# Graph network forward pass with convolution, layer norm and edge attention

A Trainium2 kernel in raw Bass, and a series of changes to it. Each change is traced through the code, then its result is given.

The kernel runs a graph network over 26 tiles of 128 nodes: a graph convolution, a layer norm, the `Q`, `K`, `V` and `SKIP` projections with edge attention, and two further projections. The pool engine gathers node rows into `ring`, the vector engine builds masks, and the tensor engine sums the rows of each `ring` slot into PSUM. In the `Q` phase `pipeline` staggers steps over 13 tile pairs. The vector engine forms sums, means and `shift`, and the scalar engine squares, roots and writes normalised tiles into the two halves of `stage`. The tensor engine transposes and projects those tiles while the pool engine copies them into `feat`. Counting semaphores such as `staged`, `turned`, `xT_ready`, `projected`, `evacuated` and `kept` order the engines, and starting increments of 2 stand for free halves.

## The inputs

The reference program's inputs, by name, type and shape:

~~~text
x: float32 [3125, 256]
src: int32 [50000]
dst: int32 [50000]
L0_gnn_W: float32 [256, 256]
L0_gnn_b: float32 [256]
L1_gnn_Wq: float32 [256, 256]
L1_gnn_bq: float32 [256]
L1_gnn_Wk: float32 [256, 256]
L1_gnn_bk: float32 [256]
L1_gnn_Wv: float32 [256, 256]
L1_gnn_bv: float32 [256]
L1_gnn_Wskip: float32 [256, 256]
L1_gnn_bskip: float32 [256]
L1_gnn_Wgate: float32 [1, 768]
L1_gnn_bgate: float32 [1]
L1_gnn_ln_w: float32 [256]
L1_gnn_ln_b: float32 [256]
L1_gnn_prelu_a: float32 []
L2_gnn_weight: float32 [256, 256]
L2_gnn_attn_l: float32 [4, 64]
L2_gnn_attn_r: float32 [4, 64]
L3_gnn_W1: float32 [256, 256]
L3_gnn_b1: float32 [256]
L3_gnn_W2: float32 [256, 256]
L3_gnn_b2: float32 [256]
~~~

## The kernel

This version passes the check below. Parts that the changes do not touch are left out, as marked.

~~~python
from contextlib import ExitStack
import concourse.bass as bass
from concourse import mybir
F32 = mybir.dt.float32
BF16 = mybir.dt.bfloat16
I32 = mybir.dt.int32
ALU = mybir.AluOpType
ACT = mybir.ActivationFunctionType
X_AXIS = mybir.AxisListType.X
P = 128
N = 3125
E = 50000
D = 256
H = 4
HD = D // H
NT = 26
USED = -(-N // P)
TAIL = N - (USED - 1) * P
ROWS = 392
FULL_ROWS = E // P
PAD_ROW = ROWS - 1
PAD_DST = 1 << 20
NW = 416
WG = 104
GRP = 8
RING = 2 * GRP
ITER = NW // RING
AW = D + 2 * H
BIG = 1.0e30
EPS = 1e-5
NPAIR = NT // 2
TABLES = 4
SW = D + 1
def ds(at, count):
    return slice(at, at + count) if isinstance(at, int) else bass.ds(at, count)
def pipeline(engine, steps):
    lead, lag = max(a for a, _ in steps), min(a for a, _ in steps)
    def peeled(rounds):
        for i in rounds:
            for ahead, step in steps:
                if 0 <= i + ahead < NPAIR:
                    step(i + ahead)
    peeled(range(-lead, -lag))
    with engine.Fori(0, NPAIR - lead + lag) as i:
        for ahead, step in steps:
            step(i + (ahead - lag))
    peeled(range(NPAIR - lead, NPAIR - lag))
def gnn_kernel(nc, x, edges, edges_t, w_all, w_l2, bias, attn, wgate, scalars, out):
    ctx = ExitStack()
    with ctx:
        def sb(name, shape, dt=F32):
            return ctx.enter_context(nc.sbuf_tensor(name, shape, dt))
        def sem(name):
            return ctx.enter_context(nc.semaphore(name))
        def table(name, width):
            return nc.dram_tensor(name, [NT * P, width], F32).ap()
        y0_table = table("y0_table", D)
        q_table = table("q_table", D)
        v_table = table("v_table", D)
        l2_table = table("l2_table", AW)
        al_table = table("al_table", H)
        sums = [nc.dram_tensor(f"sums{n}", [NT * P + P, SW], F32).ap() for n in range(TABLES)]
        edge_rows = nc.dram_tensor("edge_rows", [ROWS, 2 * P], I32).ap()
        src_rows = nc.dram_tensor("src_rows", [NW, P], F32).ap()
        feat = sb("feat", [P, NT, D])
        acc = [sb(f"acc{n}", [P, NT, AW]) for n in range(2)]
        aux = sb("aux", [P, NT, D])
        ring = sb("ring", [P, RING, D + H])
        mask = sb("mask", [P, 2, GRP, P])
        maskT = sb("maskT", [P, GRP, P])
        pairs = sb("pairs", [P, 2 * GRP * P])
        w_sb = sb("w_sb", [P, 2, 7 * D])
        w2_sb = sb("w2_sb", [P, 2, AW])
        bias_bc = sb("bias_bc", [P, 9 * D])
        wgate_bc = sb("wgate_bc", [P, 3 * D])
# ... lines 76 to 114 left out
        stats = sb("stats", [P, NT, 6])
        mv = sb("mv", [P, NT, 2])
        sd = sb("sd", [P, NT])
        rstd = sb("rstd", [P, NT])
        less_mean = sb("less_mean", [P, NT])
        feature_sums = sb("feature_sums", [P, 2])
        square_sums = sb("square_sums", [P, 2])
        shift = sb("shift", [P, NT])
        small = sb("small", [P, 4, NT])
        ral = sb("ral", [P, NT, H])
# ... lines 125 to 132 left out
        def within(tensor, at, shape, dt=F32):
            words = 1
            for n in shape[1:]:
                words *= n
            flat = tensor[:] if len(tensor.shape) == 2 else tensor[:].rearrange("p t f -> p (t f)")
            flat = flat[0:shape[0], at:at + words]
            flat = flat if dt == F32 else flat.bitcast(dt)
            names = "xyz"[:len(shape) - 1]
            sizes = dict(zip(names, shape[1:]))
            sizes.pop(names[0])
            return flat.rearrange(f"p ({' '.join(names)}) -> p {' '.join(names)}", **sizes) if len(names) > 1 else flat
        NB = NW // 32
        runs_i = within(pairs, 0, [ROWS // 4, 8 * P + 2], I32)
        runs_f = within(pairs, 8 * P + 2, [ROWS // 4, 4 * P + 1])
        falls = within(acc[0], 0, [ROWS // 4, 4 * P])
        row_i = within(acc[1], 0, [P, 2 * P], I32)
# ... lines 149 to 188 left out
        tmp64 = within(acc[0], 0, [P, NT, HD])
        prod = within(pairs, 0, [P, 2, 2 * D])
        same = within(pairs, 0, [P, GRP, P])
        earlier = within(pairs, GRP * P, [P, GRP, P])
        src_row = within(w_sb, 0, [P, 2, GRP, P])
        srcf = within(w_sb, 2 * GRP * P, [P, NW + GRP])
        before_tri = within(w_sb, 2 * GRP * P + NW + GRP, [P, P])
        zeros = within(maskT, 0, [P, SW])
        ps = ctx.enter_context(nc.psum_tensor("ps", [P, 8, 512], F32))
# ... lines 198 to 235 left out
        merged, relued, summed_up = sem("merged"), sem("relued"), sem("summed_up")
        mean_made, squared, sd_made = sem("mean_made"), sem("squared"), sem("sd_made")
        rstd_made, scale_made, kept = sem("rstd_made"), sem("scale_made"), sem("kept")
        block_turned, block_out = sem("block_turned"), sem("block_out")
        AGG0, SCORE, ATT, SPREAD = range(4)
        mask_ready = [sem(f"mask_ready{n}") for n in range(4)]
        summed = {n: sem(f"summed{n}") for n in (AGG0, ATT)}
        added = {n: sem(f"added{n}") for n in (AGG0, ATT)}
        maskT_full = {n: sem(f"maskT_full{n}") for n in (SCORE, SPREAD)}
        maskT_ready = {n: sem(f"maskT_ready{n}") for n in (SCORE, SPREAD)}
        prod_ready = sem("prod_ready")
        k_ready, scored = sem("k_ready"), sem("scored")
        ev_ready = sem("ev_ready")
        same_made, idx_steps = sem("same_made"), sem("idx_steps")
        same_ready, dup_full, idx_ready = sem("same_ready"), sem("dup_full"), sem("idx_ready")
        row_full, row_out, group_in = sem("row_full"), sem("row_out"), sem("group_in")
        chunk_used, tri_ready, srcf_ready = sem("chunk_used"), sem("tri_ready"), sem("srcf_ready")
        XW, Q, K, V, SKIP, L2P, L3P = range(7)
        NGRP = NW // GRP
        GATHERS = [AGG0, SCORE, ATT]
        squares = within(pairs, 2 * D, [P, 2, D])
        HALF = NT // 2
        def one(t, tile):
            return t[:, ds(tile, 1), 0:D].rearrange("p a b -> p (a b)")
        def two(t, p, width=D):
            return t[:, ds(p * 2, 2), 0:width]
        def part(n):
            return acc[n // 2][:, (n % 2) * HALF:(n % 2 + 1) * HALF, :]
        block = ctx.enter_context(nc.Block())
        @block.sync
        def _(sp):
            sp.dma_start(edge_cols, edges_t).then_inc(in_edges, 16)
            sp.dma_start(feat[:, 0:USED - 1, :],
                         x[0:(USED - 1) * P, :].rearrange("(t p) f -> p t f", p=P)).then_inc(in_x, 16)
            sp.wait_ge(runs_cleared, 1)
            sp.dma_start(runs_i[:, 0:8 * P], edges.rearrange("(p r) e -> p (r e)", r=4)).then_inc(in_runs, 16)
            with nc.allow_non_contiguous_dma(reason="97 edges, once"):
                sp.dma_start(runs_i[0:ROWS // 4 - 1, 8 * P:], edges[4:ROWS, 0:2].rearrange("(p r) e -> p r e", r=4)
                             [:, 0, :]).then_inc(in_runs, 16)
            sp.dma_start(edge_rows, edges).then_inc(rows_copied, 16)
            sp.wait_ge(x_tail, 1)
            sp.dma_start(feat[0:TAIL, USED - 1, :], x[(USED - 1) * P:N, :]).then_inc(in_x, 16)
            sp.dma_start(w_sb[:], w_all.rearrange("(k p) n -> p k n", p=P)).then_inc(in_w, 16)
            sp.dma_start(w2_sb[:, :, 0:D], w_l2.rearrange("(k p) n -> p k n", p=P)).then_inc(in_w, 16)
            sp.dma_start(bias_bc[:], bias.partition_broadcast(P)).then_inc(in_w, 16)
            sp.dma_start(attn_bc.rearrange("p a b -> p (a b)"), attn.partition_broadcast(P)).then_inc(in_w, 16)
            sp.dma_start(wgate_bc[:], wgate.partition_broadcast(P)).then_inc(in_w, 16)
            sp.dma_start(scal_bc[:], scalars.partition_broadcast(P)).then_inc(in_w, 16)
            def store(table_ap, src, done):
                sp.dma_start(table_ap.rearrange("(t p) f -> p t f", p=P), src).then_inc(done, 16)
            sp.wait_ge(zeros_ready, 1)
            for t in sums:
# ... lines 288 to 293 left out
                def load_row(row):
                    sp.dma_start(row_i, edges[row, :].rearrange("r e -> (r e)").partition_broadcast(P)
                                 ).then_inc(row_loaded, 16)
# ... lines 297 to 304 left out
            store(y0_table, aux[:], y0_stored)
            with sp.Fori(0, NPAIR) as p:
                sp.wait_ge(evacuated, p * 2 + (Q * NT + 4))
                sp.dma_start(q_table.rearrange("(t p) f -> p t f", p=P)[:, bass.ds(p * 2, 2), :],
# ... lines 309 to 315 left out
            with nc.allow_non_contiguous_dma(reason="16 bytes of each node, once"):
                store(al_table, acc[0][:, :, D + H:AW], l2_stored)
            def load_sources(start_row, half):
                sp.dma_start(src_row[:, half, :, :].rearrange("p w e -> p (w e)"),
                             src_rows[start_row, :].rearrange("w e -> (w e)").partition_broadcast(P)
                             ).then_inc(row_in[half], 16)
# ... lines 322 to 349 left out
        def _(pool):
# ... lines 351 to 377 left out
                def put_edges(n):
                    pool.sem_inc(pool_steps, 1)
                    pool.indirect_dma_start(out=edge_rows.rearrange("r (e s) -> (r e) s", s=2), in_=pair_i[0:n, :],
                                            out_offset=bass.IndirectOffsetOnAxis(ap=rank_i[0:n, :], axis=0),
                                            in_offset=None).then_inc(edge_put, 16)
# ... lines 383 to 392 left out
                                        ).then_inc(rows_got, 16)
            pool.wait_ge(meta_ready, 1)
            def gathers(loop, table_ap, free, per_group, later):
                before = GATHERS.index(loop) * NGRP
                with pool.Fori(0, ITER) as i:
                    for half in range(2):
                        pool.wait_ge(free, i * (2 * per_group) + (half * per_group + later))
                        pool.sem_inc(pool_steps, 1)
                        pool.tensor_copy(idx_stage[:, half, :],
                                         srcT[:, bass.ds(i * RING + half * GRP, GRP)]).then_inc(idx_staged, 1)
                        pool.wait_ge(idx_staged, i * 2 + (before + half + 1))
                        pool.sem_inc(pool_steps, 1)
                        for j in range(GRP):
                            slot = half * GRP + j
                            pool.indirect_dma_start(
                                out=ring[:, slot, 0:D], out_offset=None, in_=table_ap,
                                in_offset=bass.IndirectOffsetOnAxis(ap=idx_stage[:, half, j:j + 1], axis=0),
                            ).then_inc(got[slot], 16)
            pool.wait_ge(y0_stored, 16)
            gathers(AGG0, y0_table, summed[AGG0], GRP, GRP)
            pool.sem_inc(kept, 2)
            with pool.Fori(0, NPAIR) as p:
                for a in range(2):
                    pool.wait_ge(staged, p * 2 + (Q * NT + a + 1))
                    pool.tensor_copy(feat[:, bass.ds(p * 2 + a, 1), :].rearrange("p a b -> p (a b)"),
                                     stage[:, a, :]).then_inc(kept, 1)
            pool.wait_ge(q_stored, 16 * NPAIR)
            gathers(SCORE, q_table, scored, 4, 0)
            pool.wait_ge(scored, 4 + NW // 2)
            pool.wait_ge(v_stored, 16 * NT)
            gathers(ATT, v_table, summed[ATT], GRP, GRP)
            pool.wait_ge(l2_stored, 32)
            for t in range(USED):
                pool.indirect_dma_start(out=acc[1][:, t, :], out_offset=None, in_=l2_table,
                                        in_offset=bass.IndirectOffsetOnAxis(ap=l2_idx[:, 1, t:t + 1], axis=0),
                                        ).then_inc(l2_got, 16)
                pool.indirect_dma_start(out=ral[:, t, :], out_offset=None, in_=al_table,
                                        in_offset=bass.IndirectOffsetOnAxis(ap=l2_idx[:, 0, t:t + 1], axis=0),
                                        ).then_inc(l2_got, 16)
            pool.wait_ge(y3_ready, 1)
            pool.affine_select(out=before_tri, in_=ones[:], compare_op=ALU.is_gt, fill=0.0, base=0,
# ... lines 434 to 440 left out
                        slot = half * GRP + j
                        n = j % TABLES
                        pool.wait_ge(row_out, i * RING + (4 + slot + 1))
                        pool.sem_inc(pool_steps, 1)
                        pool.wait_ge(summed_in[n], i * (16 * RING // TABLES) + 16 * (slot // TABLES))
                        pool.sem_inc(pool_steps, 1)
                        pool.indirect_dma_start(
                            out=sums[n], in_=ring[:, slot, 0:SW], in_offset=None,
                            out_offset=bass.IndirectOffsetOnAxis(ap=idx_stage[:, half, j:j + 1], axis=0),
                            compute_op=ALU.add).then_inc(summed_in[n], 16)
                        if j == TABLES - 1:
                            pool.sem_inc(group_in, 1)
        @block.scalar
        def _(act):
            act.wait_ge(const_ready, 9)
            def turn_nodes(proj, features):
                base = proj * NT
                if features:
                    act.wait_ge(feat_ready, features)
                else:
                    act.wait_ge(kept, 2 + NT)
                with act.Fori(0, NPAIR) as i:
                    for a in range(2):
                        nc.scalar.copy(stage[:, a, :], feat[:, bass.ds(i * 2 + a, 1), :]
                                       .rearrange("p a b -> p (a b)")).then_inc(staged, 1)
                    for a in range(2):
                        act.wait_ge(turned, i * 2 + (base + a + 1))
                        act.wait_ge(projected, i * 2 + (base + a + 1))
                        nc.scalar.copy(xT[:, a, :, :].rearrange("p k n -> p (k n)"),
                                       ps[:, a, 0:2 * P]).then_inc(xT_ready, 1)
            def blocks_out(first, dst):
                for g in range(NB):
                    act.wait_ge(block_turned, first + g + 1)
                    src = ps[:, (first + g) % 2, 0:P]
                    if len(dst(g).shape) == 3:
                        src = src.rearrange("p (w h) -> p w h", h=H)
                    nc.scalar.copy(dst(g), src).then_inc(block_out, 1)
            def root(n):
                act.wait_ge(var_ready, n)
                nc.scalar.activation(sd[:], mv[:, :, 1], ACT.Sqrt, bias=eps_col[:, 0:1]).then_inc(rooted, 1)
            act.sem_inc(evacuated, 2)
            act.wait_ge(in_x, 32)
            with act.Fori(0, NPAIR) as i:
                for a in range(2):
                    nc.scalar.copy(stage[:, a, :], feat[:, bass.ds(i * 2 + a, 1), :]
                                   .rearrange("p a b -> p (a b)")).then_inc(staged, 1)
                for a in range(2):
                    act.wait_ge(turned, i * 2 + (a + 1))
                    act.wait_ge(projected, i * 2 + (a + 1))
                    nc.scalar.copy(xT[:, a, :, :].rearrange("p k n -> p (k n)"),
                                   ps[:, a, 0:2 * P]).then_inc(xT_ready, 1)
                for a in range(2):
                    act.wait_ge(projected, i * 2 + (a + 3))
                    nc.scalar.copy(aux[:, bass.ds(i * 2 + a, 1), :].rearrange("p a b -> p (a b)"),
                                   ps[:, 2 + a, 0:D]).then_inc(evacuated, 1)
            act.wait_ge(deg_ready, 1)
            nc.scalar.activation(dsq[:], deg[:], ACT.Sqrt, bias=ones[:, 0:1]).then_inc(deg_rooted, 1)
            act.wait_ge(dinv_ready, 1)
            act.wait_ge(evacuated, 2 + NT)
            for t in range(HALF, NT):
                nc.scalar.mul(aux[:, t, :], aux[:, t, :], dinv[:, t:t + 1]).then_inc(y0_ready, 1)
            blocks_out(0, lambda g: turnedT[:, g, :])
            def deviation(u, src):
                def step(p):
                    act.wait_ge(mean_made, p + (u * NPAIR + 1))
                    act.wait_ge(sd_made, p + u * NPAIR)
                    for a in range(2):
                        ins = nc.scalar.activation(squares[:, a, :], one(src, p * 2 + a), ACT.Square,
                                                   bias=less_mean[:, ds(p * 2 + a, 1)],
                                                   accum_out=square_sums[:, a:a + 1])
                    ins.then_inc(squared, 1)
                    act.wait_ge(squared, p + (u * NPAIR + 1))
                    nc.scalar.activation(sd[:, ds(p * 2, 2)], square_sums[:], ACT.Sqrt, scale=1.0 / D,
                                         bias=eps_col[:, 0:1]).then_inc(sd_made, 1)
                return step
            def normalise_to_stage(u, proj, src):
                def step(p):
                    act.wait_ge(scale_made, p + (u * NPAIR + 1))
                    for a in range(2):
                        act.wait_ge(turned, p * 2 + (proj * NT + a - 1))
                        act.wait_ge(kept, p * 2 + (u * NT + a + 1))
                        nc.scalar.activation(stage[:, a, :], one(src, p * 2 + a), ACT.Identity,
                                             scale=rstd[:, ds(p * 2 + a, 1)],
                                             bias=shift[:, ds(p * 2 + a, 1)]).then_inc(staged, 1)
                return step
            def turned_out(proj):
                def step(p):
                    for a in range(2):
                        act.wait_ge(turned, p * 2 + (proj * NT + a + 1))
                        act.wait_ge(projected, p * 2 + (proj * NT + a + 1))
                        nc.scalar.copy(xT[:, a, :, :].rearrange("p k n -> p (k n)"),
                                       ps[:, a, 0:2 * P]).then_inc(xT_ready, 1)
                return step
            pipeline(act, [(1, deviation(0, acc[0])), (0, normalise_to_stage(0, Q, acc[0])),
                           (-1, turned_out(Q))])
            turn_nodes(K, 0)
            act.sem_inc(maskT_ready[SCORE], 2)
            with act.Fori(0, ITER) as i:
                for side in range(2):
                    for half in range(2):
                        act.wait_ge(maskT_full[SCORE], i * 4 + (side * 2 + half + 1))
# ... lines 542 to 544 left out
                    if side == 0:
                        nc.scalar.copy(stage[:, 0, :], one(feat, i)).then_inc(staged, 1)
                    else:
                        act.wait_ge(turned, i + (V * NT + 1))
                        nc.scalar.copy(xT[:, 0, :, :].rearrange("p k n -> p (k n)"),
                                       ps[:, 6, 0:2 * P]).then_inc(xT_ready, 1)
                        act.wait_ge(projected, i + (V * NT + 3))
                        nc.scalar.copy(one(acc[1], i), ps[:, 7, 0:D]).then_inc(evacuated, 1)
            act.wait_ge(v_stored, 16 * NT)
            blocks_out(NB, lambda g: turnedT[:, g, :])
# ... lines 555 to 557 left out
            with act.Fori(0, NT) as t:
                nc.scalar.copy(stage[:, 0, :], one(feat, t)).then_inc(staged, 1)
                act.wait_ge(turned, t + (SKIP * NT + 1))
                nc.scalar.copy(xT[:, 0, :, :].rearrange("p k n -> p (k n)"),
                               ps[:, 0, 0:2 * P]).then_inc(xT_ready, 1)
                act.wait_ge(projected, t + (SKIP * NT + 3))
                nc.scalar.copy(one(aux, t), ps[:, 1, 0:D]).then_inc(evacuated, 1)
            act.wait_ge(logit_ready, 1)
            nc.scalar.activation(small[:, 2, :], small[:, 0, :], ACT.Sigmoid,
                                 bias=scal_bc[:, 1:2]).then_inc(gate_ready, 1)
            root(1)
            root(2)
            turn_nodes(L2P, 1)
            act.wait_ge(l2_logits, 1)
            nc.scalar.activation(alpha[:], ral[:], ACT.Exp).then_inc(l2_exps, 1)
# ... lines 573 to 590 left out
        def _(pe):
            pe.wait_ge(const_ready, 9)
            pe.wait_ge(ones_ready, 1)
            pe.sem_inc(projected, 2)
            def project(proj, w, c0, n):
                base = proj * NT
                with pe.Fori(0, NPAIR) as i:
                    for a in range(2):
                        pe.wait_ge(staged, i * 2 + (base + a + 1))
                        pe.transpose(ps[:, a, 0:P], stage[:, a, 0:P], ident[:])
                        pe.transpose(ps[:, a, P:2 * P], stage[:, a, P:2 * P], ident[:]).then_inc(turned, 1)
                    for a in range(2):
                        pe.wait_ge(xT_ready, i * 2 + (base + a + 1))
                        pe.wait_ge(evacuated, i * 2 + (base + a + 1))
                        pe.matmul(ps[:, 2 + a, 0:n], xT[:, a, 0, :], w[:, 0, c0:c0 + n], start=True, stop=False)
                        pe.matmul(ps[:, 2 + a, 0:n], xT[:, a, 1, :], w[:, 1, c0:c0 + n],
                                  start=False, stop=True).then_inc(projected, 1)
            def turn_blocks(first, src):
                for g in range(NB):
                    if first + g >= 2:
                        pe.wait_ge(block_out, first + g - 1)
                    pe.transpose(ps[:, (first + g) % 2, 0:P], src(g), ident[:]).then_inc(block_turned, 1)
            def spread_ends(n):
                pe.wait_ge(ends_ready, n)
                for side in range(2):
                    mm = pe.matmul(ps[:, 2 + side, 0:NW], same_head[:],
                                   ends[:, side, :, :].rearrange("p b n -> p (b n)"), start=True, stop=True)
                mm.then_inc(ends_spread, 1)
            def aggregate(loop, banks, width, beside=None):
                before = GATHERS.index(loop) * ITER * 16
                pe.sem_inc(summed[loop], RING)
                with pe.Fori(0, ITER) as i:
                    for half in range(2):
                        pe.wait_ge(mask_ready[loop], i * 2 + (half + 1))
                        for j in range(GRP):
                            slot = half * GRP + j
                            if loop == ATT:
                                pe.wait_ge(ev_ready, i * GRP + (half * 4 + j // 2 + 1))
                            else:
                                pe.wait_ge(got[slot], i * 16 + (before + 16))
                            pe.wait_ge(added[loop], i * RING + (slot + 1))
                            pe.matmul(ps[:, 8 - banks + j % banks, 0:width], mask[:, half, j, :],
                                      ring[:, slot, 0:width],
                                      start=True, stop=True).then_inc(summed[loop], 1)
                            if beside and j % 2 == 1:
                                beside(i, half * 4 + j // 2)
            def turn_masks(loop, i, half):
                pe.wait_ge(mask_ready[loop], i * 2 + (half + 1))
                pe.wait_ge(maskT_ready[loop], i * 4 + (2 * half + 2))
                for j in range(GRP):
                    tr = pe.transpose(ps[:, j // 4, (j % 4) * P:(j % 4 + 1) * P], mask[:, half, j, :], ident[:])
                    if j % 4 == 3:
                        tr.then_inc(maskT_full[loop], 1)
                pe.wait_ge(maskT_ready[loop], i * 4 + (2 * half + 4))
            pe.matmul(ps[:, 7, 0:NT], zero_b, zero_b[:, 0:NT], start=True, stop=False, skip_group_check=True)
            def count(i, group):
                pe.wait_ge(place_ready, i * 4 + (group + 1))
                for j in range(GRP):
                    mm = pe.matmul(ps[:, 7, 0:NT], at_place[:, group, j, :],
                                   in_tile[:, bass.ds(i * (4 * GRP) + group * GRP + j, 1), :]
                                   .rearrange("p a b -> p (a b)"),
                                   start=False, stop=False, skip_group_check=True)
                mm.then_inc(counted, 1)
            pe.wait_ge(in_w, 96)
            with pe.Fori(0, NPAIR) as i:
                for a in range(2):
                    pe.wait_ge(staged, i * 2 + (a + 1))
# ... lines 658 to 661 left out
                for a in range(2):
                    pe.wait_ge(xT_ready, i * 2 + (a + 1))
                    pe.wait_ge(evacuated, i * 2 + (a + 1))
                    pe.matmul(ps[:, 2 + a, 0:D], xT[:, a, 0, :], w_sb[:, 0, 0:D], start=True, stop=False)
                    pe.matmul(ps[:, 2 + a, 0:D], xT[:, a, 1, :], w_sb[:, 1, 0:D],
                              start=False, stop=True).then_inc(projected, 1)
                count(i, 2)
# ... lines 669 to 683 left out
                def look_up(n):
                    pe.matmul(ps[0:n, 4, 0:NT], place_hotT[:, 0:n], next_rank, start=True, stop=True)
                    pe.matmul(ps[:, 5, 0:NT], place_hot[0:n, :], tile_hot[0:n, :], start=True,
                              stop=True).then_inc(looked_up, 1)
# ... lines 688 to 707 left out
            pe.wait_ge(starts_ready, 1)
            aggregate(AGG0, 8, D)
            pe.wait_ge(added[AGG0], 8 + NW)
            def turn(proj):
                def step(p):
                    for a in range(2):
                        pe.wait_ge(staged, p * 2 + (proj * NT + a + 1))
                        pe.wait_ge(xT_ready, p * 2 + (proj * NT + a - 1))
                        pe.transpose(ps[:, a, 0:P], stage[:, a, 0:P], ident[:])
                        pe.transpose(ps[:, a, P:2 * P], stage[:, a, P:2 * P], ident[:]).then_inc(turned, 1)
                return step
            def product(proj, w, c0, n):
                def step(p):
                    for a in range(2):
                        pe.wait_ge(xT_ready, p * 2 + (proj * NT + a + 1))
                        pe.wait_ge(evacuated, p * 2 + (proj * NT + a + 1))
                        pe.matmul(ps[:, 2 + a, 0:n], xT[:, a, 0, :], w[:, 0, c0:c0 + n], start=True, stop=False)
                        pe.matmul(ps[:, 2 + a, 0:n], xT[:, a, 1, :], w[:, 1, c0:c0 + n],
                                  start=False, stop=True).then_inc(projected, 1)
                return step
            pipeline(pe, [(0, turn(Q)), (-1, product(Q, w_sb, D, D))])
            project(K, w_sb, 3 * D, D)
            def beside(proj, c0, its_bias, t, half, bank):
                if half == 0:
                    pe.wait_ge(staged, t + (proj * NT + 1))
                    pe.wait_ge(xT_ready, t + proj * NT)
                    pe.transpose(ps[:, bank, 0:P], stage[:, 0, 0:P], ident[:])
                    pe.transpose(ps[:, bank, P:2 * P], stage[:, 0, P:2 * P], ident[:]).then_inc(turned, 1)
                else:
                    pe.wait_ge(xT_ready, t + (proj * NT + 1))
                    pe.wait_ge(evacuated, t + (proj * NT + 2))
                    to = ps[:, bank + 1, 0:D]
                    pe.matmul(to, xT[:, 0, 0, :], w_sb[:, 0, c0:c0 + D], start=True, stop=False)
                    pe.matmul(to, xT[:, 0, 1, :], w_sb[:, 1, c0:c0 + D], start=False, stop=False)
                    pe.matmul(to, ones[0:1, :], bias_bc[0:1, its_bias * D:(its_bias + 1) * D], start=False,
                              stop=True).then_inc(projected, 1)
            pe.wait_ge(evacuated, 2 + (K + 1) * NT)
            pe.sem_inc(k_ready, 4)
            tile_regs = [pe.alloc_register(f"k_tile{j}") for j in range(GRP)]
            with pe.Fori(0, ITER) as i:
                for half in range(2):
# ... lines 749 to 751 left out
                    for j in range(GRP):
                        if j % 2 == 0:
                            pe.wait_ge(scored, i * 8 + (half * 4 + j // 2 + 1))
                        mm = pe.matmul(ps[:, 2 + j // 2, (j % 2) * D:(j % 2 + 1) * D], maskT[:, j, :],
                                       aux[:, bass.ds(tiles[j], 1), :].rearrange("p a b -> p (a b)"),
                                       start=True, stop=True)
                        if j % 2 == 1:
                            mm.then_inc(k_ready, 1)
                    beside(V, 2 * D, 2, i, half, 6)
            pe.wait_ge(scored, 4 + NW // 2)
            turn_blocks(NB, lambda g: score[:, g * 32:g * 32 + 32, :].rearrange("p a b -> p (a b)"))
            spread_ends(2)
            pe.wait_ge(block_out, 2 * NB)
            pe.wait_ge(exps_ready, 1)
            turn_blocks(2 * NB, lambda g: turnedT[:, g, :])
            def skip(t, step):
                if step % 4 == 0:
                    beside(SKIP, 4 * D, 4, t, step // 4, 0)
            aggregate(ATT, 4, D + H, skip)
            pe.wait_ge(added[ATT], 4 + NW)
            project(L2P, w2_sb, 0, AW)
            project(L3P, w_sb, 5 * D, 2 * D)
            pe.wait_ge(y3_ready, 1)
            with pe.Fori(0, ITER) as i:
                for half in range(2):
                    pe.load(tile_regs, tile_i[0:1, bass.ds(i * RING + half * GRP, GRP)])
                    tiles = [pe.snap(r, min_val=0, max_val=NT - 1) for r in tile_regs]
                    pe.wait_ge(mask_ready[SPREAD], i * 2 + (half + 1))
                    pe.wait_ge(same_ready, i * 2 + (half + 1))
                    pe.wait_ge(maskT_ready[SPREAD], i * 4 + (2 * half + 2))
                    for j in range(GRP):
                        mm = pe.matmul(ps[:, j // 4, (j % 4) * P:(j % 4 + 1) * P], mask[:, half, j, :],
                                       same[:, j, :], start=True, stop=True)
                        if j % 4 == 3:
                            mm.then_inc(maskT_full[SPREAD], 1)
                    pe.wait_ge(idx_ready, i * 2 + half)
                    for j in range(GRP):
                        mm = pe.matmul(ps[:, 6, j:j + 1], earlier[:, j, :], ones[:, 0:1], start=True, stop=True)
                    mm.then_inc(dup_full, 1)
                    pe.wait_ge(maskT_ready[SPREAD], i * 4 + (2 * half + 4))
                    for j in range(GRP):
# ... lines 793 to 797 left out
        def _(v):
            chain = [0]
            def link(ins):
                chain[0] += 1
                ins.then_inc(dve_seq, 1)
                v.wait_ge(dve_seq, chain[0])
            def bias(n, count=1):
                return bias_bc[:, n * D:(n + count) * D]
            def over_tiles(row, tiles=NT):
                return row.unsqueeze(1).to_broadcast([P, tiles, row.shape[-1]])
# ... lines 808 to 824 left out
            v.sem_inc(counted, 4)
            with v.Fori(0, NPAIR) as i:
                for group in range(4):
                    v.wait_ge(counted, i * 4 + (group + 1))
# ... lines 829 to 848 left out
            with v.If_ne(unsorted, 0):
                sort_step = sem("sort_step")
                made = [0]
                def then(ins, j=None):
                    made[0] += 1
                    ins.then_inc(sort_step, 1)
                    v.wait_ge(sort_step, made[0] if j is None else j * STEPS + made[0])
# ... lines 856 to 859 left out
                STEPS = 9
# ... lines 861 to 928 left out
            def evacuate(proj, write):
                base = proj * NT
                with v.Fori(0, NPAIR) as i:
                    for a in range(2):
                        v.wait_ge(projected, i * 2 + (base + a + 3))
                        write(a, lambda t: t[:, bass.ds(i * 2 + a, 1), :].rearrange("p a b -> p (a b)")
                              ).then_inc(evacuated, 1)
                v.wait_ge(evacuated, 2 + base + NT)
# ... lines 937 to 945 left out
            def make_mask(loop, slot, at):
                shape3 = [P, GRP, P]
                return v.tensor_tensor(mask[:, slot, :, :], iota_d[:].unsqueeze(1).to_broadcast(shape3),
                                       dstl[:, at].unsqueeze(2).to_broadcast(shape3),
                                       ALU.is_equal).then_inc(mask_ready[loop], 1)
            def mask_loop(loop, slot_free, per_group, later, group):
                make_mask(loop, 0, slice(0, GRP))
                with v.Fori(0, ITER) as i:
                    for half in range(2):
                        v.wait_ge(slot_free, i * (2 * per_group) + (half * per_group + later))
                        make_mask(loop, 1 - half, bass.ds(i * RING + (half + 1) * GRP, GRP))
                        if group:
                            group(i, half)
            def per_node(col, width=D):
                return col.unsqueeze(2).to_broadcast([P, NT, width])
            v.wait_ge(in_w, 96)
            for k in range(2):
                for side in range(2):
                    link(v.tensor_tensor(prod[:, 0, 0:D], w2_sb[:, k, 0:D], attn_bc[:, 1 - side, :], ALU.mult))
                    link(v.tensor_reduce(w2_sb[:, k, D + side * H:D + (side + 1) * H],
                                         prod[:, 0, 0:D].rearrange("p (h d) -> p h d", d=HD), X_AXIS, ALU.add))
            v.wait_ge(y0_ready, HALF + 1)
# ... lines 968 to 977 left out
            def spread_ends(rows, n):
                for side, e in enumerate((0, P - 1)):
                    ins = v.tensor_tensor(ends[:, side, :, :], lane[:].unsqueeze(1).to_broadcast([P, NB, 32]),
                                          rows[:, :, e].unsqueeze(2).to_broadcast([P, NB, 32]), ALU.mult)
                ins.then_inc(ends_ready, 1)
                v.wait_ge(ends_spread, n)
# ... lines 984 to 1005 left out
            def aggregate(loop):
                v.sem_inc(added[loop], 8)
                mask_loop(loop, summed[loop], GRP, 2 * GRP,
                          lambda i, half: add_group(loop, i, half, D, RING, 8, lambda j: j))
                v.wait_ge(added[loop], 8 + NW)
            norms = [0]
            def layernorm(src, dst, tiles=NT):
                norms[0] += 1
                for t in range(tiles):
                    ins = v.bn_stats(stats[:, t, :], src[:, t, :])
                link(ins)
                for t in range(tiles):
                    ins = v.bn_aggr(mv[:, t, :], stats[:, t, :])
                link(ins)
                v.sem_inc(var_ready, 1)
                v.wait_ge(rooted, norms[0])
                link(v.reciprocal(rstd[:], sd[:]))
                for t in range(tiles):
                    ins = v.tensor_scalar(dst[:, t, :], src[:, t, :], mv[:, t, 0:1], rstd[:, t:t + 1],
                                          ALU.subtract, ALU.mult)
                link(ins)
            a0, a1 = acc[0][:, :, 0:D], acc[1][:, :, 0:D]
            v.wait_ge(y0_stored, 16)
            aggregate(AGG0)
            def merge(p):
                v.tensor_tensor(two(acc[0], p), two(acc[0], p), two(acc[1], p), ALU.add).then_inc(merged, 1)
            def negated_mean(u):
                def step(p):
                    v.wait_ge(summed_up, p + (u * NPAIR + 1))
                    v.tensor_scalar(less_mean[:, ds(p * 2, 2)], feature_sums[:], -1.0 / D, None,
                                    ALU.mult).then_inc(mean_made, 1)
                return step
            def scale(u):
                def step(p):
                    v.wait_ge(sd_made, p + (u * NPAIR + 1))
                    v.reciprocal(rstd[:, ds(p * 2, 2)], sd[:, ds(p * 2, 2)]).then_inc(rstd_made, 1)
                    v.wait_ge(rstd_made, p + (u * NPAIR + 1))
                    v.scalar_tensor_tensor(out=shift[:, ds(p * 2, 2)], in0=less_mean[:, ds(p * 2, 2)], scalar=1.0,
                                           in1=rstd[:, ds(p * 2, 2)], op0=ALU.mult,
                                           op1=ALU.mult).then_inc(scale_made, 1)
                return step
            def residual(p):
                v.wait_ge(relued, p + 1)
                for a in range(2):
                    t = p * 2 + a
                    ins = v.scalar_tensor_tensor(out=one(acc[0], t), in0=one(acc[0], t), scalar=1.0,
                                                 in1=one(feat, t), op0=ALU.mult, op1=ALU.add,
                                                 accum_out=feature_sums[:, a:a + 1])
                ins.then_inc(summed_up, 1)
            def relu_scaled(p):
                v.wait_ge(merged, p + 1)
                for a in range(2):
                    ins = v.tensor_scalar(one(acc[0], p * 2 + a), one(acc[0], p * 2 + a),
                                          dinv[:, ds(p * 2 + a, 1)], 0.0, ALU.mult, ALU.max)
                ins.then_inc(relued, 1)
            def q_out(p):
                for a in range(2):
                    v.wait_ge(projected, p * 2 + (Q * NT + a + 3))
                    v.tensor_tensor(one(acc[0], p * 2 + a), ps[:, 2 + a, 0:D], bias(1),
                                    ALU.add).then_inc(evacuated, 1)
            pipeline(v, [(2, merge), (2, relu_scaled), (1, residual), (1, negated_mean(0)), (0, scale(0)), (-2, q_out)])
            v.wait_ge(evacuated, 2 + (Q + 1) * NT)
            evacuate(K, lambda a, at: v.tensor_tensor(at(aux), ps[:, 2 + a, 0:D], bias(3), ALU.add))
# ... lines 1069 to 1090 left out
            def row_maxima(values):
                link(v.tensor_tensor_scan(flat(runT), starts[:, 0:NB * P], flat(values), -BIG, ALU.add, ALU.max))
                link(v.tensor_tensor_scan(flat(runT)[:, ::-1], starts[:, 1:][:, ::-1], flat(runT)[:, ::-1], -BIG,
                                          ALU.add, ALU.max))
# ... lines 1095 to 1166 left out
            v.sem_inc(feat_ready, 1)
            evacuate(L2P, lambda a, at: v.tensor_copy(at(acc[0]), ps[:, 2 + a, 0:AW]))
            v.sem_inc(l2_ready, 1)
            v.wait_ge(l2_got, 2 * USED * 16)
# ... lines 1171 to 1196 left out
            def l3_out(a, at):
                v.tensor_copy(at(acc0_features), ps[:, 2 + a, 0:D])
                return v.tensor_tensor(at(aux), ps[:, 2 + a, D:2 * D], bias(7), ALU.add)
# ... lines 1200 to 1207 left out
            def make_same(side, at):
                v.tensor_tensor(same, src_row[:, side, :, :], srcf[:, at].unsqueeze(2).to_broadcast(shape3),
                                ALU.is_equal).then_inc(same_made, 1)
# ... lines 1211 to 1248 left out
def kernel(**inputs):
# ... lines 1250 to 1254 left out
    rows[:, 1] = PAD_DST
    rows[:E, 0], rows[:E, 1] = f["src"], f["dst"]
    cols = np.zeros((P, 2, NW), np.int32)
    cols[:, 1, :] = PAD_DST
# ... lines 1259 to 1272 left out
    aps = [nc.dram_tensor(k, a.shape, mybir.dt.from_np(a.dtype), kind="ExternalInput").ap()
           for k, a in arrays.items()]
    out = nc.dram_tensor("out", (N, D), F32, kind="ExternalOutput").ap()
# ... lines 1276 to 1278 left out
~~~

## The check

Each version is built for the chip and then run in the instruction-level simulator with its race detector on. The run must end, and the outputs must be finite and agree with the reference within bounds. A version can fail by a data race (a PSUM bank conflict among them), a semaphore race, a deadlock, NaN or inf, wrong values, a read of memory that it has not written, or a refusal by the build. The simulator fills memory that was never written with NaN and refuses most reads of bytes that still belong to an earlier tile.

## Change 1, to the kernel above

~~~diff
--- before.py
+++ after.py
@@ -253,7 +253,7 @@
         XW, Q, K, V, SKIP, L2P, L3P = range(7)
         NGRP = NW // GRP
         GATHERS = [AGG0, SCORE, ATT]
-        squares = within(pairs, 2 * D, [P, 2, D])
+        squares = within(pairs, D, [P, D])
         HALF = NT // 2
         def one(t, tile):
             return t[:, ds(tile, 1), 0:D].rearrange("p a b -> p (a b)")
@@ -410,7 +410,6 @@
                             ).then_inc(got[slot], 16)
             pool.wait_ge(y0_stored, 16)
             gathers(AGG0, y0_table, summed[AGG0], GRP, GRP)
-            pool.sem_inc(kept, 2)
             with pool.Fori(0, NPAIR) as p:
                 for a in range(2):
                     pool.wait_ge(staged, p * 2 + (Q * NT + a + 1))
@@ -458,7 +457,7 @@
                 if features:
                     act.wait_ge(feat_ready, features)
                 else:
-                    act.wait_ge(kept, 2 + NT)
+                    act.wait_ge(kept, NT)
                 with act.Fori(0, NPAIR) as i:
                     for a in range(2):
                         nc.scalar.copy(stage[:, a, :], feat[:, bass.ds(i * 2 + a, 1), :]
@@ -503,9 +502,8 @@
             def deviation(u, src):
                 def step(p):
                     act.wait_ge(mean_made, p + (u * NPAIR + 1))
-                    act.wait_ge(sd_made, p + u * NPAIR)
                     for a in range(2):
-                        ins = nc.scalar.activation(squares[:, a, :], one(src, p * 2 + a), ACT.Square,
+                        ins = nc.scalar.activation(squares, one(src, p * 2 + a), ACT.Square,
                                                    bias=less_mean[:, ds(p * 2 + a, 1)],
                                                    accum_out=square_sums[:, a:a + 1])
                     ins.then_inc(squared, 1)
@@ -518,7 +516,6 @@
                     act.wait_ge(scale_made, p + (u * NPAIR + 1))
                     for a in range(2):
                         act.wait_ge(turned, p * 2 + (proj * NT + a - 1))
-                        act.wait_ge(kept, p * 2 + (u * NT + a + 1))
                         nc.scalar.activation(stage[:, a, :], one(src, p * 2 + a), ACT.Identity,
                                              scale=rstd[:, ds(p * 2 + a, 1)],
                                              bias=shift[:, ds(p * 2 + a, 1)]).then_inc(staged, 1)
~~~

The change gives both `Square` passes of a pair one `[P, D]` `squares` buffer, drops the `sd_made` wait in `deviation`, and removes the `kept` pre-increment and wait in `normalise_to_stage`. Two things are to be checked: whether writes to `squares` and `square_sums` stay ordered without the `sd_made` wait, and whether the pool engine has finished reading each half of `stage` before `normalise_to_stage` rewrites it.

In step 0 of `deviation` the scalar engine issues `Square` for `a` = 0 and then for `a` = 1. Both now write the same `D` words at offset `D` of `pairs`. The `mean_made` wait stands before the loop, and `squared` is raised by the second pass only, so no wait lies between the two. The Trainium skill, ScalarE: Activation LUTs, states that back-to-back ACTIVATEs overlap by about 93 ns, so issue order does not end the first write before the second. The race detector refuses that second write. The step does not read these bytes back, so they are scratch and it is the detector's rule that is broken.

`square_sums` holds a second fault: with the `sd_made` wait gone, the `Square` of pair 1 rewrites column 0 unordered against the `Sqrt` of pair 0.

On `stage`, `turned` counts the tensor engine's transposes and not the pool engine's copies, so pair 1 overwrites pair 0 unordered. Both come later, because `pipeline` issues `deviation(0)` before `deviation(1)` and before any `normalise_to_stage`.

Verdict: it fails with a data race.

Result: the version failed with a data race.

~~~text
RaceCondition: Single-core race (core 0)
WRITE(pairs) without proper synchronization with prior op WRITE(pairs) which is Activation instruction #106, but this WRITE is only synchronized with Activation instructions through #105.
Prior Instruction I-972 : ACT Activation wait:S[mean_made]>=1 out=[dt.float32@pairs_set+256:[[2048, 128], [1, 256]], dt.float32@square_sums_set:[[2, 128], [1, 1]]] in=[dt.float32@acc0_set:[[6864, 128], [1, 256]], dt.float32@less_mean_set:[[26, 128], [1, 1]], 1, 0] func=ActivationFunctionType.Square 
Current Instruction I-973 : ACT Activation out=[dt.float32@pairs_set+256:[[2048, 128], [1, 256]], dt.float32@square_sums_set+1:[[2, 128], [1, 1]]] in=[dt.float32@acc0_set+264:[[6864, 128], [1, 256]], dt.float32@less_mean_set+1:[[26, 128], [1, 1]], 1, 0] func=ActivationFunctionType.Square  update:S[squared]++1
~~~

## Change 2, to the kernel above

~~~diff
--- before.py
+++ after.py
@@ -410,7 +410,6 @@
                             ).then_inc(got[slot], 16)
             pool.wait_ge(y0_stored, 16)
             gathers(AGG0, y0_table, summed[AGG0], GRP, GRP)
-            pool.sem_inc(kept, 2)
             with pool.Fori(0, NPAIR) as p:
                 for a in range(2):
                     pool.wait_ge(staged, p * 2 + (Q * NT + a + 1))
@@ -458,7 +457,7 @@
                 if features:
                     act.wait_ge(feat_ready, features)
                 else:
-                    act.wait_ge(kept, 2 + NT)
+                    act.wait_ge(kept, NT)
                 with act.Fori(0, NPAIR) as i:
                     for a in range(2):
                         nc.scalar.copy(stage[:, a, :], feat[:, bass.ds(i * 2 + a, 1), :]
@@ -518,7 +517,6 @@
                     act.wait_ge(scale_made, p + (u * NPAIR + 1))
                     for a in range(2):
                         act.wait_ge(turned, p * 2 + (proj * NT + a - 1))
-                        act.wait_ge(kept, p * 2 + (u * NT + a + 1))
                         nc.scalar.activation(stage[:, a, :], one(src, p * 2 + a), ACT.Identity,
                                              scale=rstd[:, ds(p * 2 + a, 1)],
                                              bias=shift[:, ds(p * 2 + a, 1)]).then_inc(staged, 1)
~~~

The change removes the pool engine's initial `kept` increment of 2 and the `kept` wait in `normalise_to_stage`, and lowers the wait in `turn_nodes` to `NT`. Two things are to be checked: whether each half of `stage` has been copied into `feat` before `normalise_to_stage` writes it again, and whether `kept` at `NT` means that all `NT` copies into `feat` have finished.

`normalise_to_stage` writes half `a` of `stage` for tile 2p + a. Two engines read that half: the tensor engine's transposes, which raise `turned`, and the pool engine's `tensor_copy` into `feat`, which raises `kept`. For pair 1, `a` = 0, the wait left on a reader is `turned` at 2 + 26 + 0 - 1 = 27, met by the transposes of tile 0. The step's other wait, `scale_made`, follows the vector engine's `scale`, which waits for `sd_made` and for no copy.

The pool copy of tile 0 starts once `staged` is 27 and reports only in `kept`, which this step no longer reads. In the first trip of the scalar engine's `Fori`, the write of tile 2 into `stage[:, 0, :]` is therefore unordered against that read. This is a data race, and `feat` tile 0 can receive values of tile 2.

The copy loop makes 13 trips of two, 26 increments, and the initial 2 is gone. `act.wait_ge(kept, NT)` is met only after the last copy, so that place holds, but it stands after the pipeline and does not order the earlier writes.

Verdict: it fails with a data race.

Result: the version failed with a data race.

~~~text
RaceCondition: Single-core race (core 0)
WRITE(stage) without proper synchronization with prior op READ(stage) which is Pool instruction #489, but this WRITE is only synchronized with Pool instructions through #480.
Prior Instruction I-355 :  PL TensorCopy out=[dt.float32@feat_set:R[Pool_tmp_360][[6656, 128], [1, 256]]] in=[dt.float32@stage_set:[[512, 128], [1, 256]]]  update:S[kept]++1
Current Instruction I-1049 : ACT Activation out=[dt.float32@stage_set:[[512, 128], [1, 256]]] in=[dt.float32@acc0_set:R[Activation_tmp_1041][[6864, 128], [1, 256]], dt.float32@shift_set:R[Activation_tmp_1045][[26, 128], [1, 1]], dt.float32@rstd_set:R[Activation_tmp_1047][[26, 128], [1, 1]], 0] func=ActivationFunctionType.Identity  update:S[staged]++1
~~~

## Change 3, to the kernel above

~~~diff
--- before.py
+++ after.py
@@ -725,7 +725,7 @@
                         pe.matmul(ps[:, 2 + a, 0:n], xT[:, a, 1, :], w[:, 1, c0:c0 + n],
                                   start=False, stop=True).then_inc(projected, 1)
                 return step
-            pipeline(pe, [(0, turn(Q)), (-1, product(Q, w_sb, D, D))])
+            pipeline(pe, [(-1, product(Q, w_sb, D, D)), (0, turn(Q))])
             project(K, w_sb, 3 * D, D)
             def beside(proj, c0, its_bias, t, half, bank):
                 if half == 0:
@@ -769,7 +769,7 @@
                     beside(SKIP, 4 * D, 4, t, step // 4, 0)
             aggregate(ATT, 4, D + H, skip)
             pe.wait_ge(added[ATT], 4 + NW)
-            project(L2P, w2_sb, 0, AW)
+            pipeline(pe, [(-1, product(L2P, w2_sb, 0, AW)), (0, turn(L2P))])
             project(L3P, w_sb, 5 * D, 2 * D)
             pe.wait_ge(y3_ready, 1)
             with pe.Fori(0, ITER) as i:
~~~

The change lists `product` at offset -1 before `turn` at offset 0 in the `Q` pipeline on the tensor engine, and runs `L2P` through the same pipeline instead of `project`. Two things are to be checked: whether every wait on `xT_ready`, `staged`, `turned` and `projected` can still be met in the new order, and whether `turn(L2P)` writes `ps` banks 0 and 1 only after their earlier contents are read.

With offsets -1 and 0, `pipeline` has `lead` 0 and `lag` -1. It peels `turn(0)`, loops 12 trips of `product(i)` and `turn(i + 1)`, and ends with `product(12)`. For `Q`, `normalise_to_stage` of pair p needs `turn(p - 1)`, which follows `product(p - 2)`. That needs `turned_out(p - 2)`, which the scalar engine issues earlier. `turned_out(p - 1)` needs `projected` only through pair p - 2, because the count starts at 2. `product(p)` needs `q_out(p - 1)`, which stands behind `scale(p + 1)`. That needs `deviation(p + 1)`, issued before `turned_out(p)`. For `L2P`, `turn_nodes` stages a pair, awaits `turned` and fills `xT`, which is the tensor engine's order too. Every wait looks back.

Before `L2P`, banks 0 and 1 hold the `SKIP` transposes and product. The scalar engine issues both final reads before the `stage` copies that raise `staged` to 131 and 132, and `turn(0)` waits for those counts. The Trainium skill, PSUM — Partial Sum Buffer, calls ScalarE's queue strict FIFO. Later, `turn` of pair p waits for `xT_ready` at 2p + 129 + a, the read of pair p - 1 from the same bank.

Verdict: it passes the check.

Result: the version passed the check.

## Change 4, to the kernel above

~~~diff
--- before.py
+++ after.py
@@ -458,7 +458,7 @@
                 if features:
                     act.wait_ge(feat_ready, features)
                 else:
-                    act.wait_ge(kept, 2 + NT)
+                    act.wait_ge(kept, NT)
                 with act.Fori(0, NPAIR) as i:
                     for a in range(2):
                         nc.scalar.copy(stage[:, a, :], feat[:, bass.ds(i * 2 + a, 1), :]
~~~

The change lowers the `kept` wait at the start of `turn_nodes` from `2 + NT` to `NT` and leaves the pool engine's increments of `kept` as they are. Two things are to be checked: whether `kept` at `NT` means that every tile of `feat` has been written, and whether the pool engine has finished reading the last pair in `stage` before `turn_nodes` rewrites it.

The pool engine raises `kept` by 2 with `pool.sem_inc(kept, 2)` and then by 1 for each copy, 13 trips of two. After n copies the count is 2 + n, so 26 is reached after 24 copies, tiles 0 to 23. The copies of tiles 24 and 25 lie outside `act.wait_ge(kept, NT)`. `turn_nodes` reads those two tiles from `feat` in trip 12, a second fault that its first trip precedes.

The same two copies read `stage[:, 0, :]` and `stage[:, 1, :]`. The highest earlier `kept` wait on the scalar engine is in `normalise_to_stage` for pair 12, `a` = 1: 24 + 0 + 1 + 1 = 26, no more than the new one. The closing `turned_out` steps wait for `turned` and `projected`, both counts of the tensor engine.

In trip 0 `turn_nodes` copies tile 0 of `feat` into `stage[:, 0, :]`. Nothing orders that write after the pool engine's read of tile 24 from the same bytes. This is a data race on `stage`, and tile 24 of `feat` can take the values of tile 0.

Verdict: it fails with a data race.

Result: the version failed with a data race.

~~~text
RaceCondition: Single-core race (core 0)
WRITE(stage) without proper synchronization with prior op READ(stage) which is Pool instruction #513, but this WRITE is only synchronized with Pool instructions through #512.
Prior Instruction I-356 :  PL TensorCopy out=[dt.float32@feat_set:R[Pool_tmp_361][[6656, 128], [1, 256]]] in=[dt.float32@stage_set:[[512, 128], [1, 256]]]  update:S[kept]++1
Current Instruction I-1114 : ACT TensorCopy out=[dt.float32@stage_set:[[512, 128], [1, 256]]] in=[dt.float32@feat_set:R[Activation_tmp_1121][[6656, 128], [1, 256]]]  update:S[staged]++1
~~~

## Change 5, to the kernel above

~~~diff
--- before.py
+++ after.py
@@ -410,7 +410,6 @@
                             ).then_inc(got[slot], 16)
             pool.wait_ge(y0_stored, 16)
             gathers(AGG0, y0_table, summed[AGG0], GRP, GRP)
-            pool.sem_inc(kept, 2)
             with pool.Fori(0, NPAIR) as p:
                 for a in range(2):
                     pool.wait_ge(staged, p * 2 + (Q * NT + a + 1))
@@ -458,7 +457,7 @@
                 if features:
                     act.wait_ge(feat_ready, features)
                 else:
-                    act.wait_ge(kept, 2 + NT)
+                    act.wait_ge(kept, NT)
                 with act.Fori(0, NPAIR) as i:
                     for a in range(2):
                         nc.scalar.copy(stage[:, a, :], feat[:, bass.ds(i * 2 + a, 1), :]
@@ -503,7 +502,6 @@
             def deviation(u, src):
                 def step(p):
                     act.wait_ge(mean_made, p + (u * NPAIR + 1))
-                    act.wait_ge(sd_made, p + u * NPAIR)
                     for a in range(2):
                         ins = nc.scalar.activation(squares[:, a, :], one(src, p * 2 + a), ACT.Square,
                                                    bias=less_mean[:, ds(p * 2 + a, 1)],
@@ -518,7 +516,6 @@
                     act.wait_ge(scale_made, p + (u * NPAIR + 1))
                     for a in range(2):
                         act.wait_ge(turned, p * 2 + (proj * NT + a - 1))
-                        act.wait_ge(kept, p * 2 + (u * NT + a + 1))
                         nc.scalar.activation(stage[:, a, :], one(src, p * 2 + a), ACT.Identity,
                                              scale=rstd[:, ds(p * 2 + a, 1)],
                                              bias=shift[:, ds(p * 2 + a, 1)]).then_inc(staged, 1)
~~~

The change removes the `sd_made` wait in `deviation`, the `kept` wait in `normalise_to_stage` and the pool engine's initial `kept` increment, and lowers the `turn_nodes` wait to `NT`. Two things are to be checked: whether `square_sums` is read by the `Sqrt` before the next pair's `Square` rewrites it, and whether the pool engine has read each half of `stage` before `normalise_to_stage` rewrites it.

`deviation(0)` ends with the `Sqrt` that reads both columns of `square_sums` and raises `sd_made`. `pipeline` issues `deviation(1)` directly after it, and its first `Square` has column 0 as `accum_out`. The one wait between them is `mean_made` at 2. The vector engine raises that in `negated_mean` of pair 1, which it issues before `scale` of pair 0, its first wait on `sd_made`. The count therefore reaches 2 whether or not the `Sqrt` has finished. The Trainium skill, ScalarE: Activation LUTs, states that back-to-back ACTIVATEs overlap, so issue order does not separate them. The write of `square_sums` races with the read.

The write of pair 1 into `stage[:, 0, :]` waits for `turned` at 27, the tensor engine's transposes of tile 0. The pool engine's copy of tile 0 reports only in `kept`, which this step no longer awaits, so a second race lies on `stage`. It comes later: `deviation(1)` is peeled before even the first `normalise_to_stage`. The wait in `turn_nodes` is sound, since 13 trips of two copies give 26 with no initial 2.

Verdict: it fails with a data race.

Result: the version failed with a data race.

~~~text
RaceCondition: Single-core race (core 0)
WRITE(square_sums) without proper synchronization with prior op READ(square_sums) which is Activation instruction #108, but this WRITE is only synchronized with Activation instructions through #107.
Prior Instruction I-975 : ACT Activation wait:S[squared]>=1 out=[dt.float32@sd_set:[[26, 128], [1, 2]]] in=[dt.float32@square_sums_set:[[2, 128], [1, 2]], dt.float32@eps_col_set:[[1, 128], [1, 1]], 0.00390625, 0] func=ActivationFunctionType.Sqrt  update:S[sd_made]++1
Current Instruction I-977 : ACT Activation wait:S[mean_made]>=2 out=[dt.float32@pairs_set+512:[[2048, 128], [1, 256]], dt.float32@square_sums_set:[[2, 128], [1, 1]]] in=[dt.float32@acc0_set+528:[[6864, 128], [1, 256]], dt.float32@less_mean_set+2:[[26, 128], [1, 1]], 1, 0] func=ActivationFunctionType.Square 
~~~

## Change 6, to the kernel above

~~~diff
--- before.py
+++ after.py
@@ -1040,7 +1040,7 @@
                     v.wait_ge(sd_made, p + (u * NPAIR + 1))
                     v.reciprocal(rstd[:, ds(p * 2, 2)], sd[:, ds(p * 2, 2)]).then_inc(rstd_made, 1)
                     v.wait_ge(rstd_made, p + (u * NPAIR + 1))
-                    v.scalar_tensor_tensor(out=shift[:, ds(p * 2, 2)], in0=less_mean[:, ds(p * 2, 2)], scalar=1.0,
+                    v.scalar_tensor_tensor(out=shift[:, ds(p * 2, 2)], in0=mv[:, ds(p * 2, 2), 0], scalar=-1.0,
                                            in1=rstd[:, ds(p * 2, 2)], op0=ALU.mult,
                                            op1=ALU.mult).then_inc(scale_made, 1)
                 return step
~~~

The change makes `scale` compute `shift` from column 0 of `mv` with a scalar of -1.0, in place of `less_mean` with a scalar of 1.0. Two things are to be checked: whether `mv[:, ds(p * 2, 2), 0]` holds the means of the same pair of `acc[0]` tiles when `scale` reads it, and whether the new product has the sign that `normalise_to_stage` needs in its bias.

`mv` is filled by `v.bn_aggr(mv[:, t, :], stats[:, t, :])` inside `layernorm`. The `Q` phase takes its mean by another route: `residual` accumulates `feature_sums`, and `negated_mean` turns them into `less_mean`. `layernorm` is defined shortly before this pipeline, and the lines from its definition to `pipeline(v, ...)` are printed and hold no call to it. A call there would also stop the vector engine at `v.wait_ge(rooted, norms[0])`. The scalar engine raises `rooted` in `root(1)`, after its own `Q` pipeline, which needs `scale_made` from this very step.

So when `scale(0)` runs in the peeled rounds, after `sd_made` reaches 1, it reads `mv[:, 0:2, 0]` with no mean of any tile in it. This is a read of memory that the kernel has not written, and the simulator holds NaN there.

The sign holds. The new product is mean times -1.0 times `rstd`. The old one is `less_mean`, already scaled by `-1.0 / D`, times 1.0 times `rstd`. `Identity` with scale `rstd` and bias `shift` needs -mean times `rstd`, which both forms denote. The operand is at fault.

Verdict: it reads memory that it has not written, or goes out of bounds.

Result: the version read memory that it had not written, or went out of bounds.

~~~text
RuntimeError: Attempt to read data for sbuf tensor mv (id: 58) accessed memory that's uninitialized
~~~

## Change 7, to the kernel above

~~~diff
--- before.py
+++ after.py
@@ -410,7 +410,6 @@
                             ).then_inc(got[slot], 16)
             pool.wait_ge(y0_stored, 16)
             gathers(AGG0, y0_table, summed[AGG0], GRP, GRP)
-            pool.sem_inc(kept, 2)
             with pool.Fori(0, NPAIR) as p:
                 for a in range(2):
                     pool.wait_ge(staged, p * 2 + (Q * NT + a + 1))
@@ -458,7 +457,7 @@
                 if features:
                     act.wait_ge(feat_ready, features)
                 else:
-                    act.wait_ge(kept, 2 + NT)
+                    act.wait_ge(kept, NT)
                 with act.Fori(0, NPAIR) as i:
                     for a in range(2):
                         nc.scalar.copy(stage[:, a, :], feat[:, bass.ds(i * 2 + a, 1), :]
~~~

The change removes the pool engine's initial increment of `kept` by 2 and lowers the `kept` wait in `turn_nodes` to `NT`, leaving the wait in `normalise_to_stage` as it is. Two things are to be checked: whether `kept` at `NT` means that all `NT` copies into `feat` have finished, and whether the first `kept` wait in `normalise_to_stage` can be met before any `staged` increment for `Q`.

The pool engine's loop makes 13 trips of two copies, each with `.then_inc(kept, 1)`. Without the initial 2 the count after the loop is 26, which is `NT`. The wait in `turn_nodes` is met once the last copy has finished, so that place holds.

The first write of `normalise_to_stage`, with p, `a` and `u` all 0, waits for `kept` at 0 + 0 + 0 + 1 = 1. `kept` is 0, and the first copy would raise it. That copy waits for `staged` at `Q * NT + 0 + 1` = 27. The `XW` loop leaves `staged` at 13 times 2 = 26, and the 27th increment belongs to the `Identity` activation that stands behind the `kept` wait. The scalar engine waits for the pool engine, and the pool engine for the scalar engine.

The others cannot break the circle. The tensor engine's `turn(0)` also waits for `staged` at 27. The vector engine passes `scale` of pairs 0 and 1, whose `deviation` steps are peeled first, and stops in `scale` of pair 2 at `sd_made` 3. The kernel deadlocks.

Verdict: it deadlocks.

Result: the version deadlocked.

~~~text
DeadlockException: Deadlock detected!
simulate(): machine quiescent with 6 timeline(s) still parked — deadlock:
  Core 0: ACT waits for PL, PL waits for ACT.
  The program has branches, so an instruction said to be still to come may never run.
  Core 0: ACT is stuck at I-986 (Activation, kernel.py:521): kept (Sem200) is 0 and must be >= 1. PL I-355 (TensorCopy, kernel.py:416) would add 1, but comes 1 instruction after I-5076, where PL is stuck; 1 more instruction would add to it.
  Core 0: PL is stuck at I-5076 (FusedRegOps, just before kernel.py:416): staged (Sem187) is 26 and must be >= 27. ACT I-986 (Activation, kernel.py:521) would add 1, but ACT is stuck at it; 13 more instructions would add to it.
[cut]
~~~

## Change 8, to the kernel above

~~~diff
--- before.py
+++ after.py
@@ -253,7 +253,7 @@
         XW, Q, K, V, SKIP, L2P, L3P = range(7)
         NGRP = NW // GRP
         GATHERS = [AGG0, SCORE, ATT]
-        squares = within(pairs, 2 * D, [P, 2, D])
+        squares = within(pairs, D, [P, D])
         HALF = NT // 2
         def one(t, tile):
             return t[:, ds(tile, 1), 0:D].rearrange("p a b -> p (a b)")
@@ -458,7 +458,7 @@
                 if features:
                     act.wait_ge(feat_ready, features)
                 else:
-                    act.wait_ge(kept, 2 + NT)
+                    act.wait_ge(kept, NT)
                 with act.Fori(0, NPAIR) as i:
                     for a in range(2):
                         nc.scalar.copy(stage[:, a, :], feat[:, bass.ds(i * 2 + a, 1), :]
@@ -503,9 +503,8 @@
             def deviation(u, src):
                 def step(p):
                     act.wait_ge(mean_made, p + (u * NPAIR + 1))
-                    act.wait_ge(sd_made, p + u * NPAIR)
                     for a in range(2):
-                        ins = nc.scalar.activation(squares[:, a, :], one(src, p * 2 + a), ACT.Square,
+                        ins = nc.scalar.activation(squares, one(src, p * 2 + a), ACT.Square,
                                                    bias=less_mean[:, ds(p * 2 + a, 1)],
                                                    accum_out=square_sums[:, a:a + 1])
                     ins.then_inc(squared, 1)
@@ -518,7 +517,6 @@
                     act.wait_ge(scale_made, p + (u * NPAIR + 1))
                     for a in range(2):
                         act.wait_ge(turned, p * 2 + (proj * NT + a - 1))
-                        act.wait_ge(kept, p * 2 + (u * NT + a + 1))
                         nc.scalar.activation(stage[:, a, :], one(src, p * 2 + a), ACT.Identity,
                                              scale=rstd[:, ds(p * 2 + a, 1)],
                                              bias=shift[:, ds(p * 2 + a, 1)]).then_inc(staged, 1)
~~~

The change shrinks `squares` to one shared `[P, D]` buffer, removes the `sd_made` wait in `deviation` and the `kept` wait in `normalise_to_stage`, and lowers the `turn_nodes` wait to `NT`. Two things are to be checked: whether `kept` at `NT` means that every copy into `feat` has finished, and whether the pool engine has read each half of `stage` before `normalise_to_stage` rewrites it.

`kept` starts at 2 through `pool.sem_inc(kept, 2)` and gains 1 per copy, so 26 stands for 24 copies. Tiles 24 and 25 are uncovered when `turn_nodes` passes its wait, which is a fault at the end of the `Q` phase. In `normalise_to_stage` the waits left are `scale_made` and `turned`, and neither follows the pool engine's copies. The write of pair 1 into `stage[:, 0, :]` is unordered against the copy of tile 0, a fault in the first trip of the scalar engine's `Fori`.

The first fault stands before both, in `deviation(0)`, which `pipeline` peels ahead of every `normalise_to_stage`. Its two `Square` passes, `a` = 0 and `a` = 1, now write the same `D` words at offset `D` of `pairs`. The `mean_made` wait precedes both, and `squared` is raised by the second alone, so no wait separates the writes. The race detector refuses the second.

The step reads back only `square_sums`, so this overlap breaks the detector's rule on scratch bytes. The dropped `sd_made` wait adds one more fault in `deviation(1)`, where column 0 of `square_sums` is rewritten unordered against the `Sqrt` of pair 0.

Verdict: it fails with a data race.

Result: the version failed with a data race.

~~~text
RaceCondition: Single-core race (core 0)
WRITE(pairs) without proper synchronization with prior op WRITE(pairs) which is Activation instruction #106, but this WRITE is only synchronized with Activation instructions through #105.
Prior Instruction I-973 : ACT Activation wait:S[mean_made]>=1 out=[dt.float32@pairs_set+256:[[2048, 128], [1, 256]], dt.float32@square_sums_set:[[2, 128], [1, 1]]] in=[dt.float32@acc0_set:[[6864, 128], [1, 256]], dt.float32@less_mean_set:[[26, 128], [1, 1]], 1, 0] func=ActivationFunctionType.Square 
Current Instruction I-974 : ACT Activation out=[dt.float32@pairs_set+256:[[2048, 128], [1, 256]], dt.float32@square_sums_set+1:[[2, 128], [1, 1]]] in=[dt.float32@acc0_set+264:[[6864, 128], [1, 256]], dt.float32@less_mean_set+1:[[26, 128], [1, 1]], 1, 0] func=ActivationFunctionType.Square  update:S[squared]++1
~~~
